# A change to a kernel

A Trainium2 kernel in raw Bass. Each change is traced through the code before it is run; then its result is given, and at the end why.

## The inputs

From the reference program:

~~~python
kernel_name = 'mk_xattn_ffn_d1_seqx_r4_0a30d2'
~~~

The reference program's inputs, by name, type and shape:

~~~text
x: float32 [128, 128, 256]
ctx_1024: float32 [128, 128, 256]
L0_xattn_wq: float32 [256, 256]
L0_xattn_wk: float32 [256, 256]
L0_xattn_wv: float32 [256, 256]
L0_xattn_wo: float32 [256, 256]
L0_ffn_W_in: float32 [256, 1024]
L0_ffn_b_in: float32 [1024]
L0_ffn_W_out: float32 [1024, 256]
L0_ffn_b_out: float32 [256]
~~~

## The kernel

This version passes the check below. Parts that the changes do not touch are left out, as marked.

~~~python
from contextlib import ExitStack
import concourse.bass as bass
from concourse import mybir
ALU = mybir.AluOpType
ACT = mybir.ActivationFunctionType
F32 = mybir.dt.float32
F16 = mybir.dt.float16
I16 = mybir.dt.int16
I32 = mybir.dt.int32
U32 = mybir.dt.uint32
AX_X = mybir.AxisListType.X
AX_XY = mybir.AxisListType.XY
RMAX = bass.bass_isa.ReduceOp.max
P = 128
HD = 16
NH = P // HD
NF = P // 2
KTOP = 4
UNROLL = 8
PEELED = 8
LAST = 5
INT16 = 32767.0
INT8 = 127.0
TINY = 1e-8
EPS = 1e-5
OUT_AFTER = (2, 4, 6, 7)
C_DFT = 0
C_INV = C_DFT + P
C_ID = C_INV
C_MASK = C_ID + P
C_IOTA = C_MASK + P
C_LOW = C_IOTA + HD
C_KEEP = C_LOW + 1
C_ALL = C_KEEP + 3
W_UP = 64.0
Q_DOWN = 2.0 ** -22
G_UP = P / 2.0
CORR_UP = W_UP * W_UP * Q_DOWN * G_UP
# ... lines 39 to 42 left out
    table = np.zeros((P, C_ALL), np.float64)
# ... lines 44 to 58 left out
    table[:, C_ID:C_ID + P] = np.eye(P)
    table[:, C_MASK:C_MASK + P] = (t[:, None] % NH) == (t[None, :] % NH)
    table[:, C_IOTA:C_IOTA + HD] = np.arange(HD)
    table[:, C_LOW] = t // NH + P
    keep = (t % NF != 0).astype(np.float64)
    table[:, C_KEEP] = keep * Q_DOWN
    table[:, C_KEEP + 1] = -keep * Q_DOWN
    table[:, C_KEEP + 2] = (1 - keep) * Q_DOWN
    return table.astype(np.float32), inv16
def xattn_ffn_kernel(nc, x, ctx_in, ctx_turned, wq, wk, wv, wo, w_in, b_in, w_out, b_out, table, inv_table, out, x1_dram):
    B, L, D = x.shape
    FF = w_in.shape[0]
    DC = D // P
    FC = FF // P
    PAIRS = B // 2
    QUADS = B // 4
    assert L == P and DC == 2 and (PAIRS - PEELED) % UNROLL == 0 and QUADS % 2 == 0
    x_v = x.rearrange("(n b) l d -> n l b d", b=2)
    c_v = ctx_in.rearrange("(n b) l d -> n l b d", b=2)
# ... lines 78 to 80 left out
    with ExitStack() as ctx:
        def sb(name, shape, dt):
            return ctx.enter_context(nc.sbuf_tensor(name, shape, dt))
        def sem(name):
            return ctx.enter_context(nc.semaphore(name))
# ... lines 86 to 103 left out
        hmax = sb("hmax", [P, QUADS, FC], F32)
# ... lines 105 to 108 left out
        wout_rel = sb("wout_rel", [P, FC], F32)
        z_scale = sb("z_scale", [P, FC], F32)
        one = sb("one", [P, 12], F32)
        x_amax, x_up, h_amax, h_up, y_scale, wo_top, wo_topr, wo_part, xm_part, hm_part = [
            one[:, n:n + 1] for n in range(10)]
        ARENA = 14700
        arena = sb("arena", [P, ARENA], F32)
        at = [0]
        def cut(n, words, shape):
            a = at[0]
            at[0] += n * words
            assert at[0] <= ARENA
            return [arena[:, a + k * words:a + (k + 1) * words].rearrange(shape[0], **shape[1]) for k in range(n)]
        PAIR = ("p (b d) -> p b d", dict(b=2))
        FOUR = ("p (c b l) -> p c b l", dict(c=2, b=2))
# ... lines 124 to 129 left out
        HALVES = ("p (s k) -> p s k", dict(s=2))
# ... lines 131 to 140 left out
        SMALL = ("p (g k) -> p g k", dict(g=4))
# ... lines 142 to 161 left out
        half = cut(1, 2, ("p (b d) -> p b d", dict(b=2)))[0]
        raw = xnt[:, :, :, :, :].rearrange("p n c b l -> p (n c b l)")[:, PAIRS * 512 - 10240:PAIRS * 512]
        w_in_raw = raw[:, 0:2048].rearrange("p (c d) -> p c d", c=FC)
        w_out_raw = raw[:, 2048:4096].rearrange("p (c n) -> p c n", c=FC)
        w_in_i = raw[:, 4096:5120].bitcast(I16).rearrange("p (c d) -> p c d", c=FC)
        w_out_i = raw[:, 5120:6144].bitcast(I16).rearrange("p (c d) -> p c d", c=FC)
        w_in_qt = raw[:, 6144:8192].rearrange("p (c d) -> p c d", c=FC)
        w_attn_raw = raw[:, 8192:10240].rearrange("p (w c n) -> p w c n", w=4, c=DC)
        at = [0]
        xi = cut(1, 512, ("p (k) -> p k", {}))[0].bitcast(I16).rearrange("p (c n t) -> p c n t", c=2, n=2)
        hid = cut(4, 512, ("p (k) -> p k", {}))
        hq = [v.bitcast(I16) for v in cut(2, 256, ("p (k) -> p k", {}))]
        gbuf = [v.bitcast(F16).rearrange("p (s f t) -> p s f t", s=2, f=FC)
                for v in cut(2, FC * 512, ("p (k) -> p k", {}))]
        yq = cut(1, 2048, ("p (m b d) -> p m b d", dict(m=2, b=4)))[0]
        bank = [ctx.enter_context(nc.psum_tensor(f"bank{n}", [P, 512], F32)) for n in range(8)]
        four = lambda n: bank[n][:, :].rearrange("p (c b l) -> p c b l", c=2, b=2)
        freq = lambda n: bank[n][:, :].rearrange("p (c r b f) -> p c r b f", c=2, r=2, b=2)
        pair = lambda n: bank[n][:, :].rearrange("p (b d) -> p b d", b=2)
        names = """const_in direct_in weights_in w_in_loaded ffn_in w_in_rounded w_in_back w_in_ready
            half_ready p1 p2 rstd1 rstd2 ln1 ln1_stats ln2_stats front_cf front_fx
            cf_out fx_out v_done k_done q_done vt_out q_out q_patched terms_done sums_done inv_done
            sc_top hd_done top_done shift_done exp_done w16_done wrep_done mt_done mt_out ot_done
            ot_out ot_low fx_low cf_low sum_high cs_ready ct_high ct_ready w_high w_split y_done x1_done xn1_done xnt_done xnt_out xmax_part x_chain w_chain ln_chain
            wo_chain sc_chain xmax_all xmax_done x_scale wtop_all xi_done xhi_done xlo_done b_mm
            b_gelu b_max hmax_part hmax_all h_scale c_mm c_gelu c_hq c_hi c_lo c_y c_x1b
            c_out""".split()
        S = {n: sem("s_" + n) for n in names}
        s_x_in = [sem(f"s_x_in{n}") for n in range(UNROLL)]
        s_t_in = sem("s_t_in")
        s_c_in = [sem(f"s_c_in{n}") for n in range(2)]
        s_x1_st = sem("s_x1_st")
        s_x1_ld = [sem(f"s_x1_ld{n}") for n in range(2)]
        s_out = [sem(f"s_out{n}") for n in range(2)]
        def wait(eng, s, n):
            if isinstance(n, int) and n <= 0:
                return
            eng.wait_ge(s, n)
        def upto(n):
            return min(n, PAIRS) if isinstance(n, int) else n
        s_passed = sem("s_passed")
        def wait_apart(eng, s, n):
            eng.wait_ge(s, n)
            if not isinstance(n, int):
                eng.sem_inc(s_passed, 1)
        def steps(eng, step, last=LAST):
            for t in range(PEELED):
                step(t, t % UNROLL)
            with eng.Fori(PEELED // UNROLL, PAIRS // UNROLL) as j:
                for k in range(UNROLL):
                    step(j * UNROLL + k, k)
            for t in range(PAIRS, PAIRS + last):
                step(t, t % UNROLL)
        def active(t, lagged):
            if isinstance(t, int):
                return 0 <= t - lagged < PAIRS
            return True
        def landed(t, n):
            return 16 * (t // 2 + 1) if isinstance(t, int) else (t - n % 2) * 8 + 16
        block = ctx.enter_context(nc.Block())
        @block.sync
        def _(sp):
            sp.dma_start(w_in_raw, w_in.rearrange("(c p) d -> p c d", p=P)).then_inc(S["w_in_loaded"], 16)
            sp.dma_start(cst[:, :], table).then_inc(S["const_in"], 16)
            sp.dma_start(w_out_raw, w_out.rearrange("(c p) n -> p c n", p=P)).then_inc(S["ffn_in"], 16)
            def rows(v, p):
                if isinstance(p, int):
                    return v[p]
                names = "abcde"[:len(v.shape) - 1]
                return v[(bass.ds(p, 1),) + (slice(None),) * (len(v.shape) - 1)].rearrange(
                    f"n {' '.join(names)} -> (n {names[0]}) {' '.join(names[1:])}")
            def load_x(t, n):
                wait(sp, S["x1_done"], t - (UNROLL - 1))
                sp.dma_start(xin[n], rows(x_v, t)).then_inc(s_x_in[n], 16)
            def load_context(t, n):
                wait(sp, S["front_cf"], t - 1)
                sp.dma_start(cin[n % 2], rows(c_v, t)).then_inc(s_c_in[n % 2], 16)
            def load_turned(p):
                wait(sp, S["ct_ready"], p)
                sp.dma_start(cturn, rows(ctx_turned, p)).then_inc(s_t_in, 16)
            load_x(0, 0)
            load_context(0, 0)
            for n, w in enumerate((wq, wv, wo, wk)):
                sp.dma_start(w_attn_raw[:, n, :, :], w.rearrange("(c p) n -> p c n", p=P)).then_inc(S["weights_in"], 16)
            sp.dma_start(inv16[:, :, :, :], inv_table).then_inc(S["direct_in"], 16)
            load_x(1, 1)
            load_context(1, 1)
            sp.dma_start(b_in_sb[:, :], b_in.rearrange("(c p) -> p c", p=P), allow_slow_non_contiguous=True).then_inc(S["ffn_in"], 16)
            sp.dma_start(b_out_sb[:, :], b_out.rearrange("(a n) -> a n", a=1).broadcast_to([P, D])).then_inc(S["ffn_in"], 16)
            def step(t, n):
                if active(t, 0) and not (isinstance(t, int) and t < 2):
                    load_x(t, n)
                if active(t, 1) and not (isinstance(t, int) and t < 3):
                    load_context(t - 1, n - 1)
                if active(t, LAST + 1):
                    p = t - (LAST + 1)
                    wait(sp, S["x1_done"], p + 1)
                    sp.dma_start(rows(x1_v, p), x1).then_inc(s_x1_st, 16)
                if active(t, 2):
                    load_turned(t - 2)
            steps(sp, step, LAST + 1)
            sp.wait_ge(s_x1_st, 16 * PAIRS)
            sp.wait_ge(S["rstd2"], PAIRS)
            sp.wait_ge(S["xnt_out"], PAIRS)
            def load_x1(q, m):
                wait(sp, s_out[m], 16 * ((q - m) // 2) if isinstance(q, int) else (q - m) * 8)
                sp.dma_start(yq[:, m, :, :], rows(x1_q, q)).then_inc(s_x1_ld[m], 16)
            def store(q, m):
                wait(sp, S["c_out"], q + 1)
                sp.dma_start(rows(out_q, q), yq[:, m, :, :]).then_inc(s_out[m], 16)
            load_x1(0, 0)
            load_x1(1, 1)
            with sp.Fori(0, QUADS // 2 - 1) as i:
                for m in range(2):
                    store(i * 2 + m, m)
                    load_x1(i * 2 + (m + 2), m)
            store(QUADS - 2, 0)
            store(QUADS - 1, 1)
            for m in range(2):
                sp.wait_ge(s_out[m], 16 * (QUADS // 2))
        @block.tensor
        def _(pe):
            pe.wait_ge(S["const_in"], 16)
            pe.wait_ge(S["w_in_rounded"], 1)
# ... lines 286 to 292 left out
            PARTS = ((0, 0), (1, 0), (0, 1))
            def dft_context(p, n):
                m = n % 2
                wait(pe, s_c_in[m], landed(p, n))
                wait(pe, S["cf_low"], p)
                for c in range(DC):
                    for b in range(2):
                        last = nc.tensor.matmul(freq(1)[:, c, :, b, :], cin[m][:, b, c * P:(c + 1) * P], dft, start=True, stop=True)
                last.then_inc(S["front_cf"], 1)
            def dft_norm(p, n):
                m = n % 2
                wait(pe, S["ln1"], p + 1)
                wait(pe, S["fx_low"], p)
                for c in range(DC):
                    for b in range(2):
                        last = nc.tensor.matmul(freq(2)[:, c, :, b, :], xn[:, b, c * P:(c + 1) * P], dft, start=True, stop=True)
                last.then_inc(S["front_fx"], 1)
            def project_k(p):
                wait(pe, S["cf_low"], p + 1)
                wait(pe, S["terms_done"], p)
                for r in range(2):
                    for c in range(DC):
                        for n, (i, j) in enumerate(PARTS):
                            last = nc.tensor.matmul(bank[3][:, r * D:(r + 1) * D], cf16[:, i, c, r, :], w16[:, j, 3, c, :],
                                                    start=c == 0 and n == 0, stop=c == DC - 1 and n == 2)
                last.then_inc(S["k_done"], 1)
# ... lines 319 to 336 left out
            def mixing(p):
                wait(pe, S["wrep_done"], p + 1)
                wait(pe, S["x1_done"], p)
                for c in range(DC):
                    for b in range(2):
                        last = nc.tensor.transpose(four(0)[:, c, b, :], wrep[:, 2 * c + b, :, :].rearrange("p r h -> p (r h)"), ident)
                last.then_inc(S["mt_done"], 1)
            def turn_ln2(p, n):
                wait(pe, S["xn1_done"], p + 1)
                wait(pe, S["ot_out"], upto(p + 2))
                for c in range(DC):
                    for b in range(2):
                        last = nc.tensor.transpose(four(7)[:, c, b, :], xn1[:, b, c * P:(c + 1) * P], ident)
                last.then_inc(S["xnt_done"], 1)
            def attend(p, n):
                wait(pe, S["mt_out"], p + 1)
                wait(pe, S["vt_out"], p + 1)
                wait(pe, S["xnt_out"], p - 1)
                for c in range(DC):
                    for b in range(2):
                        last = nc.tensor.matmul(four(7)[:, c, b, :], vt[n % 2][:, c, b, :], mt[:, c, b, :], start=True, stop=True)
                last.then_inc(S["ot_done"], 1)
# ... lines 359 to 397 left out
            steps(pe, step)
            pe.wait_ge(S["top_done"], PAIRS)
            pe.wait_ge(S["x1_done"], PAIRS)
            pe.wait_ge(S["xnt_out"], PAIRS)
            def hidden(q, f, b):
                for s in range(2):
                    for c in range(DC):
                        rhs = xq[:, bass.ds(q, 1), s, c, :].rearrange("p q t -> p (q t)")
                        last = nc.tensor.matmul(bank[b][:, :], win16[:, c, f * P:(f + 1) * P], rhs,
                                                start=s == 0 and c == 0, stop=s == 1 and c == DC - 1)
                return last
            with pe.Fori(0, QUADS) as q:
                pe.wait_ge(S["xlo_done"], q + 1)
                for f in range(FC):
                    pe.wait_ge(S["b_gelu"], q * FC + (f + 1))
                    hidden(q, f, f).then_inc(S["b_mm"], 1)
            pe.wait_ge(S["b_gelu"], (QUADS + 1) * FC)
            def output(q, m, tchunk):
                wait(pe, S["c_out"], q)
                for f in range(FC):
                    wait(pe, S["c_lo"], q * FC + (f + 1))
                    for s in range(2):
                        last = nc.tensor.matmul(bank[4 + tchunk][:, 0:D], gbuf[m][:, s, f, tchunk * P:(tchunk + 1) * P],
                                                wout16[:, f, :], start=f == 0 and s == 0, stop=f == FC - 1 and s == 1)
                last.then_inc(S["c_y"], 1)
            def quad(q, m, has_hidden, has_output):
                for f in range(FC):
                    if has_hidden:
                        wait(pe, S["c_gelu"], q * FC + (f - 3))
                        hidden(q, f, f % 4).then_inc(S["c_mm"], 1)
                    if has_output and f in OUT_AFTER:
                        output(q - 1, 1 - m, OUT_AFTER.index(f))
            quad(0, 0, True, False)
            quad(1, 1, True, True)
            with pe.Fori(1, QUADS // 2) as i:
                quad(i * 2, 0, True, True)
                quad(i * 2 + 1, 1, True, True)
            quad(QUADS, 0, False, True)
        @block.scalar
        def _(act):
            def copy(dst, src, done):
                nc.scalar.activation(dst, src, ACT.Copy).then_inc(S[done], 1)
            act.wait_ge(S["weights_in"], 64)
            nc.scalar.activation(w16[:, 0], w_attn_raw, ACT.Copy, scale=W_UP).then_inc(S["w_high"], 1)
            for f in range(FC // 2):
                act.wait_ge(S["w_in_back"], f + 1)
                last = nc.scalar.activation(win16[:, :, f * P:(f + 1) * P], bank[f][:, 0:D].rearrange("p (c e) -> p c e", c=DC), ACT.Copy)
            last.then_inc(S["w_in_ready"], 1)
            act.wait_ge(S["w_in_ready"], 2)
            def normalize(dst, src, rs, nm, done):
                for b in range(2):
                    last = nc.scalar.activation(dst[:, b, :], src[:, b, :], ACT.Identity, bias=nm[:, b, :], scale=rs[:, b, :])
                last.then_inc(S[done], 1)
            def step(t, n):
                if active(t, 3):
                    p, m = t - 3, (n - 3) % 2
                    act.wait_ge(S["shift_done"], p + 1)
                    wait(act, S["w16_done"], p - 1)
                    nc.scalar.activation(ex[m], shift, ACT.Exp, scale=1.0 / CORR_UP).then_inc(S["exp_done"], 1)
                if active(t, 1):
                    p = t - 1
# ... lines 459 to 469 left out
                if active(t, 3):
                    p, m = t - 3, (n - 3) % 2
                    act.wait_ge(S["v_done"], p + 1)
                    wait(act, S["ot_done"], p - 1)
                    nc.scalar.activation(vt[m].rearrange("p c b l -> p (c b l)"), bank[6][:, :], ACT.Copy, scale=1.0 / W_UP).then_inc(S["vt_out"], 1)
                if active(t, 2):
                    p, m = t - 2, n % 2
# ... lines 477 to 479 left out
                if active(t, 1):
# ... lines 481 to 484 left out
                    nc.scalar.activation(qs[:, 1, :], bank[4][:, D:2 * D], ACT.Copy, scale=keep)
                    nc.scalar.activation(qs[:, 2, :], bank[4][:, 0:D], ACT.Copy, scale=minus_keep).then_inc(S["q_out"], 1)
                if active(t, 5):
                    p, m = t - 5, (n - 5) % 2
                    act.wait_ge(S["rstd2"], p + 1)
                    wait(act, S["xmax_part"], p)
                    wait(act, S["xnt_done"], p)
# ... lines 492 to 510 left out
                    act.wait_ge(S["xnt_done"], p + 1)
                    dst = xnt[:, p, :, :, :] if isinstance(p, int) else xnt[:, bass.ds(p, 1), :, :, :].rearrange("p n c b l -> p (n c) b l")
                    copy(dst, four(7), "xnt_out")
            steps(act, step)
            act.wait_ge(S["x_scale"], 1)
            def gelu(dst, b, f, done):
                nc.scalar.activation(dst, bank[b][:, :], ACT.Gelu, bias=b_in_sb[:, f:f + 1],
                                     scale=z_scale[:, f:f + 1]).then_inc(S[done], 1)
            act.nop().then_inc(S["b_gelu"], FC)
            def first(q):
                for f in range(FC):
                    act.wait_ge(S["b_mm"], q * FC + (f + 1))
                    act.wait_ge(S["b_max"], q * FC + (f + 1))
                    gelu(hid[f % 4], f, f, "b_gelu")
            first(0)
            with act.Fori(1, QUADS) as q:
                first(q)
            act.wait_ge(S["h_scale"], 1)
            def quad(q):
                for f in range(FC):
                    act.wait_ge(S["c_mm"], q * FC + (f + 1))
                    wait(act, S["c_hq"], q * FC + (f - 3))
                    gelu(hid[f % 4], f % 4, f, "c_gelu")
            quad(0)
            with act.Fori(1, QUADS) as q:
                quad(q)
        @block.gpsimd
        def _(pool):
            pool.wait_ge(S["wo_chain"], 1)
            nc.gpsimd.partition_all_reduce(wo_top, wo_part, P, RMAX).then_inc(S["wtop_all"], 1)
            pool.wait_ge(S["w_in_ready"], 2)
            nc.gpsimd.memset(half, -0.5).then_inc(S["half_ready"], 1)
            pool.wait_ge(S["half_ready"], 1)
            def rstd(p, m, mv, rs, nm, stats, chain, taken, done):
                pool.wait_ge(S[stats], p + 1)
                wait_apart(pool, S[stats], p + 1)
                if not isinstance(p, int) or p > 1:
                    wait_apart(pool, S[taken], p - 1)
                nc.gpsimd.tensor_scalar(nm[m], mv[m][:, :, 0:1], -1.0, None, ALU.mult)
                nc.gpsimd.tensor_scalar(rs[m], mv[m][:, :, 1:2], EPS, None, ALU.add).then_inc(S[chain], 1)
                pool.wait_ge(S[chain], p * 2 + 1)
                nc.gpsimd.tensor_tensor(rs[m], rs[m], half, ALU.pow).then_inc(S[chain], 1)
                pool.wait_ge(S[chain], p * 2 + 2)
                nc.gpsimd.tensor_tensor(nm[m], nm[m], rs[m], ALU.mult).then_inc(S[done], 1)
            def step(t, n):
                if active(t, 2):
                    p = t - 2
                    pool.wait_ge(S["terms_done"], p + 1)
                    wait(pool, S["cs_ready"], p)
                    nc.gpsimd.tensor_tensor(csum, prod[:, :, 0, :], prod[:, :, 1, :], ALU.add).then_inc(S["sums_done"], 1)
                if active(t, 2):
                    p = t - 2
                    pool.wait_ge(S["sum_high"], p + 1)
                    nc.gpsimd.tensor_tensor(cs16[:, 1], csum, cs16[:, 0], ALU.subtract).then_inc(S["cs_ready"], 1)
                if active(t, 5):
                    rstd(t - 5, (n - 5) % 2, mv2, rs2, nm2, "ln2_stats", "p2", "xn1_done", "rstd2")
                if active(t, 0):
                    rstd(t, n % 2, mv1, rs1, nm1, "ln1_stats", "p1", "ln1", "rstd1")
                if active(t, 4):
                    pool.wait_ge(S["ot_out"], t - 4 + 1)
                    nc.gpsimd.tensor_tensor(ot16[:, 1], ot32, ot16[:, 0], ALU.subtract).then_inc(S["ot_low"], 1)
                if active(t, 2):
                    p, m = t - 2, n % 2
                    pool.wait_ge(S["ct_high"], p + 1)
                    nc.gpsimd.tensor_tensor(ct16[:, 1], cturn, ct16[:, 0], ALU.subtract).then_inc(S["ct_ready"], 1)
            steps(pool, step)
            pool.wait_ge(S["sc_chain"], 1)
            nc.gpsimd.partition_all_reduce(x_amax, xm_part, P, RMAX).then_inc(S["xmax_all"], 1)
            pool.wait_ge(S["hmax_part"], 1)
            nc.gpsimd.partition_all_reduce(h_amax, hm_part, P, RMAX).then_inc(S["hmax_all"], 1)
            def bias(q, m):
                wait(pool, s_x1_ld[m], 16 * ((q - m) // 2 + 1) if isinstance(q, int) else (q - m) * 8 + 16)
                nc.gpsimd.tensor_tensor(yq[:, m, :, :], yq[:, m, :, :], b_out_sb[:, :].unsqueeze(1).broadcast_to([P, 4, D]),
                                        ALU.add).then_inc(S["c_x1b"], 1)
            with pool.Fori(0, QUADS // 2) as i:
                bias(i * 2, 0)
                bias(i * 2 + 1, 1)
        @block.vector
        def _(dve):
            V = nc.vector
            chain = [0]
            def link(ins):
                chain[0] += 1
                ins.then_inc(S["w_chain"], 1)
                dve.wait_ge(S["w_chain"], chain[0])
            def round_rows(raw, top_, up, ints):
                link(V.tensor_reduce(top_[:, :], raw, AX_X, ALU.max, apply_absolute_value=True))
                link(V.tensor_scalar(top_[:, :], top_[:, :], TINY, None, ALU.max))
                link(V.reciprocal(up[:, :], top_[:, :]))
                link(V.tensor_scalar(up[:, :], up[:, :], INT8, None, ALU.mult))
                link(V.tensor_tensor(ints, raw, up[:, :].unsqueeze(2).broadcast_to([P, FC, D]), ALU.mult))
# ... lines 602 to 605 left out
            flat = lambda v: v.rearrange("p w c n -> p (w c n)")
            V.scalar_tensor_tensor(flat(w16[:, 1]), flat(w_attn_raw), W_UP, flat(w16[:, 0]), ALU.mult, ALU.subtract).then_inc(S["w_split"], 1)
            dve.wait_ge(S["ffn_in"], 48)
            round_rows(w_out_raw, wout_max, wout_up, w_out_i)
            V.tensor_copy(wout16[:, :, :], w_out_i)
            V.tensor_reduce(wo_part, wout_max[:, :], AX_X, ALU.max).then_inc(S["wo_chain"], 1)
            for f in range(FC // 2, FC):
                dve.wait_ge(S["w_in_back"], f + 1)
# ... lines 614 to 619 left out
            def statistics1(t, n):
                wait(dve, s_x_in[n], 16 * (t // UNROLL + 1) if isinstance(t, int) else (t - n) * (16 // UNROLL) + 16)
                wait(dve, S["ln1_stats"], t)
                for b in range(2):
                    last = V.bn_stats(st1[:, b, :], xin[n][:, b, :])
                last.then_inc(S["ln_chain"], 1)
            def moments1(t, n):
                m = n % 2
                wait_apart(dve, S["ln_chain"], t + 1)
                if not isinstance(t, int) or t > 1:
                    wait_apart(dve, S["rstd1"], t - 1)
                for b in range(2):
                    last = V.bn_aggr(mv1[m][:, b, :], st1[:, b, :])
                last.then_inc(S["ln1_stats"], 1)
            def spread(p, n):
                m = n % 2
                dve.wait_ge(S["hd_done"], p + 1)
                V.tensor_tensor(hot, cst[:, C_IOTA:C_IOTA + HD].unsqueeze(1).unsqueeze(3).broadcast_to([P, 4, HD, KTOP]),
                                head_dim_i.unsqueeze(2).broadcast_to([P, 4, HD, KTOP]), ALU.is_equal).then_inc(S["w_chain"], 1)
                dve.wait_ge(S["exp_done"], p + 1)
                V.tensor_reduce(ssum[:, :, 0:1], ex[m], AX_X, ALU.add).then_inc(S["w_chain"], 1)
            def select(p, n):
                m = n % 2
                dve.wait_ge(S["w_chain"], p * 5 + (base + 1))
                V.tensor_tensor(hot, hot, ex[m].unsqueeze(2).broadcast_to([P, 4, HD, KTOP]), ALU.mult).then_inc(S["w_chain"], 1)
                dve.wait_ge(S["w_chain"], p * 5 + (base + 2))
                V.reciprocal(rsum[:, :, 0:1], ssum[:, :, 0:1]).then_inc(S["w_chain"], 1)
                dve.wait_ge(S["w_chain"], p * 5 + (base + 3))
                wait(dve, S["wrep_done"], p)
                V.tensor_reduce(wmix, hot, AX_X, ALU.add).then_inc(S["w_chain"], 1)
            def weigh(p):
                dve.wait_ge(S["w_chain"], p * 5 + (base + 5))
                V.tensor_tensor(wmix, wmix, rsum[:, :, 0:1].broadcast_to([P, 4, HD]), ALU.mult).then_inc(S["w16_done"], 1)
            def mix_out(p):
                dve.wait_ge(S["mt_done"], p + 1)
                wait(dve, S["ot_done"], p)
                V.tensor_tensor(mt.rearrange("p c b l -> p (c b) l"), four(0).rearrange("p c b l -> p (c b) l"),
                                mask.unsqueeze(1).broadcast_to([P, 4, P]), ALU.mult).then_inc(S["mt_out"], 1)
            def take_low(dst, src, high, ready, done, p):
                dve.wait_ge(S[ready], p + 1)
                V.tensor_tensor(dst, src, high, ALU.subtract).then_inc(S[done], 1)
            def patch_q(p):
                dve.wait_ge(S["q_out"], p + 1)
                V.scalar_tensor_tensor(qs[:, 2, :], bank[4][:, D:2 * D], drop, qs[:, 2, :], ALU.mult, ALU.add).then_inc(S["q_patched"], 1)
            def products(p):
                dve.wait_ge(S["k_done"], p + 1)
                wait(dve, S["cs_ready"], p)
                ps = bank[3][:, :].rearrange("p (r e) -> p r e", r=2)
                V.tensor_tensor(prod[:, 0, :, :], qs[:, 0:2, :], ps, ALU.mult)
                dve.wait_ge(S["q_patched"], p + 1)
                V.tensor_tensor(prod[:, 1, :, :], qs[:, 1:3, :], ps, ALU.mult).then_inc(S["terms_done"], 1)
            def residual(p, n):
                dve.wait_ge(S["y_done"], p + 1)
                wait(dve, s_x1_st, p * 16)
                wait(dve, S["xn1_done"], p)
                V.scalar_tensor_tensor(x1, pair(0), 1.0 / W_UP, xin[n], ALU.mult, ALU.add).then_inc(S["x1_done"], 1)
            def statistics2(p):
                dve.wait_ge(S["x1_done"], p + 1)
                wait(dve, S["ln2_stats"], p)
                for b in range(2):
                    last = V.bn_stats(st2[:, b, :], x1[:, b, :])
                last.then_inc(S["x_chain"], 1)
            def moments2(p, n):
                m = n % 2
                wait_apart(dve, S["x_chain"], p + 1)
                if not isinstance(p, int) or p > 1:
                    wait_apart(dve, S["rstd2"], p - 1)
                for b in range(2):
                    last = V.bn_aggr(mv2[m][:, b, :], st2[:, b, :])
                last.then_inc(S["ln2_stats"], 1)
            def magnitude(p, n):
                wait_apart(dve, S["xn1_done"], p + 1)
                V.tensor_reduce(xmax[:, bass.ds(p, 1)], xn1, AX_XY, ALU.max, apply_absolute_value=True).then_inc(S["xmax_part"], 1)
            def top_values(p, n):
                m = n % 2
                wait_apart(dve, S["inv_done"], p + 1)
                for g in range(4):
                    last = V.max(top[m][:, g, :], four(5)[:, g // 2, g % 2, :])
                last.then_inc(S["sc_top"], 1)
            def top_places(p, n):
                m = n % 2
                dve.wait_ge(S["sc_top"], p * 2 + 1)
                wait(dve, S["exp_done"], p)
                V.tensor_tensor(shift, top[m][:, :, 0:KTOP], top[m][:, :, 0:1].broadcast_to([P, 4, KTOP]), ALU.subtract).then_inc(S["shift_done"], 1)
                for g in range(4):
                    last = V.max_index(lag[m][:, g, :], top[m][:, g, :], four(5)[:, g // 2, g % 2, :])
                last.then_inc(S["top_done"], 1)
            def negate_lags(p, n):
                m = n % 2
                dve.wait_ge(S["top_done"], p + 1)
                V.scalar_tensor_tensor(head_dim_i, lag[m][:, :, 0:KTOP], -1.0, low.unsqueeze(1).broadcast_to([P, 4, KTOP]),
                                       ALU.mult, ALU.add).then_inc(S["sc_top"], 1)
            def head_lags(p):
                dve.wait_ge(S["sc_top"], p * 2 + 2)
                V.tensor_scalar(head_dim_i, head_dim_i, HD - 1, None, ALU.bitwise_and).then_inc(S["hd_done"], 1)
            base = chain[0]
            def step(t, n):
                if active(t, 1):
                    take_low(cf16[:, 1].rearrange("p c r k -> p (c r k)"), bank[1][:, :],
                             cf16[:, 0].rearrange("p c r k -> p (c r k)"), "cf_out", "cf_low", t - 1)
                if active(t, 5):
                    residual(t - 5, (n - 5) % UNROLL)
                if active(t, 3):
                    head_lags(t - 3)
                if active(t, 1):
                    take_low(fx16[:, 1].rearrange("p c r k -> p (c r k)"), bank[2][:, :],
                             fx16[:, 0].rearrange("p c r k -> p (c r k)"), "fx_out", "fx_low", t - 1)
                if active(t, 5):
                    statistics2(t - 5)
                if active(t, 3):
                    spread(t - 3, n - 3)
                if active(t, 5):
                    moments2(t - 5, n - 5)
                if active(t, 4):
                    mix_out(t - 4)
                if active(t, 3):
                    select(t - 3, n - 3)
                if active(t, 0):
                    statistics1(t, n)
                if active(t, 3):
                    weigh(t - 3)
                if active(t, 0):
                    moments1(t, n)
                if active(t, 1):
                    patch_q(t - 1)
                if active(t, 2):
                    top_values(t - 2, n - 2)
                if active(t, 5):
                    magnitude(t - 5, n - 5)
                if active(t, 2):
                    top_places(t - 2, n - 2)
                if active(t, 1):
                    products(t - 1)
                if active(t, 2):
                    negate_lags(t - 2, n - 2)
            steps(dve, step)
            sc = [0]
            def then(ins):
                sc[0] += 1
                ins.then_inc(S["sc_chain"], 1)
                dve.wait_ge(S["sc_chain"], sc[0])
            dve.wait_ge(S["xmax_part"], PAIRS)
            then(V.tensor_reduce(xm_part, xmax[:, :], AX_X, ALU.max))
            dve.wait_ge(S["xmax_all"], 1)
            then(V.tensor_scalar(x_amax, x_amax, TINY, None, ALU.max))
            then(V.reciprocal(x_up, x_amax))
            then(V.tensor_scalar(x_up, x_up, INT16, None, ALU.mult))
            then(V.tensor_scalar(z_scale[:, :], win_max[:, :], x_amax, 1.0 / INT8, ALU.mult, ALU.mult))
            V.tensor_scalar(z_scale[:, :], z_scale[:, :], 1.0 / INT16, None, ALU.mult).then_inc(S["x_scale"], 1)
            def round_x(q):
                src = xnt[:, bass.ds(q * 2, 2), :, :, :].rearrange("p n c b l -> p c n (b l)")
                wait(dve, S["xlo_done"], q)
                V.tensor_scalar(xi, src, x_up, None, ALU.mult).then_inc(S["xi_done"], 1)
                dve.wait_ge(S["xi_done"], q + 1)
                V.tensor_copy(xq[:, bass.ds(q, 1), 0, :, :].rearrange("p q c t -> p (q c t)"),
                              xi.rearrange("p c n t -> p (c n t)")).then_inc(S["xhi_done"], 1)
                dve.wait_ge(S["xhi_done"], q + 1)
                V.tensor_tensor(xq[:, bass.ds(q, 1), 1, :, :].rearrange("p q c t -> p (q c t)"),
                                xi.rearrange("p c n t -> p (c n t)"),
                                xq[:, bass.ds(q, 1), 0, :, :].rearrange("p q c t -> p (q c t)"),
                                ALU.subtract).then_inc(S["xlo_done"], 1)
            dve.wait_ge(S["xnt_out"], PAIRS)
            round_x(0)
            V.engine_nop().then_inc(S["b_max"], 4)
            def largest(q):
                for f in range(FC):
                    dve.wait_ge(S["b_gelu"], q * FC + (f + 1 + FC))
                    V.tensor_reduce(hmax[:, bass.ds(q, 1), f], hid[f % 4], AX_X, ALU.max, apply_absolute_value=True).then_inc(S["b_max"], 1)
            with dve.Fori(0, QUADS - 1) as q:
                round_x(q + 1)
                largest(q)
            largest(QUADS - 1)
            dve.wait_ge(S["b_max"], 4 + QUADS * FC)
            V.tensor_reduce(hm_part, hmax[:, :, :], AX_XY, ALU.max).then_inc(S["hmax_part"], 1)
            dve.wait_ge(S["hmax_all"], 1)
            then(V.tensor_scalar(h_amax, h_amax, TINY, None, ALU.max))
            then(V.reciprocal(h_up, h_amax))
            then(V.tensor_scalar(y_scale, h_amax, wo_top, 1.0 / INT8, ALU.mult, ALU.mult))
            then(V.tensor_scalar(y_scale, y_scale, 1.0 / INT16, None, ALU.mult))
            V.tensor_scalar(h_up, h_up, INT16, None, ALU.mult).then_inc(S["h_scale"], 1)
            dve.wait_ge(S["h_scale"], 1)
            def round_h(q, m):
                for f in range(FC):
                    dve.wait_ge(S["c_gelu"], q * FC + (f + 1))
                    V.tensor_scalar(hq[f % 2], hid[f % 4], h_up, None, ALU.mult).then_inc(S["c_hq"], 1)
                    if f == 0:
                        wait(dve, S["c_y"], (q - 1) * 4)
                    dve.wait_ge(S["c_hq"], q * FC + (f + 1))
                    V.tensor_scalar(gbuf[m][:, 0, f, :], hq[f % 2], wout_rel[:, f:f + 1], None, ALU.mult).then_inc(S["c_hi"], 1)
                    dve.wait_ge(S["c_hi"], q * FC + (f + 1))
                    V.scalar_tensor_tensor(gbuf[m][:, 1, f, :], hq[f % 2], wout_rel[:, f:f + 1], gbuf[m][:, 0, f, :],
                                           ALU.mult, ALU.subtract).then_inc(S["c_lo"], 1)
            def finish(q, m):
                dve.wait_ge(S["c_x1b"], q + 1)
                for k in range(4):
                    dve.wait_ge(S["c_y"], q * 4 + (k + 1))
                    last = V.scalar_tensor_tensor(yq[:, m, k, :], bank[4 + k][:, 0:D], y_scale, yq[:, m, k, :], ALU.mult, ALU.add)
                last.then_inc(S["c_out"], 1)
            dve.wait_ge(s_x1_st, 16 * PAIRS)
            round_h(0, 0)
            round_h(1, 1)
            finish(0, 0)
            with dve.Fori(1, QUADS // 2) as i:
                round_h(i * 2, 0)
                finish(i * 2 - 1, 1)
                round_h(i * 2 + 1, 1)
                finish(i * 2, 0)
            finish(QUADS - 1, 1)
_INS = ["x", "ctx_1024", "ctx_turned", "L0_xattn_wq", "L0_xattn_wk", "L0_xattn_wv", "L0_xattn_wo",
        "L0_ffn_W_in", "L0_ffn_b_in", "L0_ffn_W_out", "L0_ffn_b_out"]
def kernel(**inputs):
    import numpy as _np
    import concourse.bacc as _bacc
    from concourse import mybir as _mybir
    from concourse.bass_utils import run_bass_kernel_spmd as _run
    nc = _bacc.Bacc("TRN2", target_bir_lowering=False, num_devices=1)
    arrays, args = {}, []
    c = _np.asarray(inputs["ctx_1024"])
    turned = c.reshape(c.shape[0] // 2, 2, P, 2, P).transpose(0, 4, 3, 1, 2).reshape(-1, P, 2, 2 * P)
    inputs = dict(inputs, ctx_turned=turned)
    for name in _INS:
        a = _np.asarray(inputs[name])
        if name.endswith("W_in"):
            a = a.T
        if name[-2:] in ("wq", "wk", "wv"):
            a = a.reshape(2 * P, NH, 2, HD).transpose(0, 2, 3, 1).reshape(a.shape)
        a = _np.ascontiguousarray(a)
        arrays[f"in_{name}"] = a
        args.append(nc.dram_tensor(f"in_{name}", a.shape, _mybir.dt.from_np(a.dtype), kind="ExternalInput").ap())
    for name, table in zip(("table", "inverse_table"), constants()):
        arrays[name] = table
        args.append(nc.dram_tensor(name, table.shape, _mybir.dt.from_np(table.dtype), kind="ExternalInput").ap())
    shape = inputs["x"].shape
    args.append(nc.dram_tensor("out_0", shape, _mybir.dt.float32, kind="ExternalOutput").ap())
    args.append(nc.dram_tensor("x1_scratch", shape, _mybir.dt.float32, kind="Internal").ap())
    xattn_ffn_kernel(nc, *args)
    return _run(nc, [arrays], core_ids=[0]).results[0]["out_0"]
~~~

## The check

Each version is built for the chip and then run in the instruction-level simulator with its race detector on. The run must end, and the outputs must be finite and agree with the reference within bounds. A version can fail by a data race, a semaphore race, a deadlock, NaN or inf, wrong values, a read of memory that it has not written, or a refusal by the build. The simulator fills memory that was never written with NaN and refuses most reads of bytes that still belong to an earlier tile.

## Change 1, to the kernel above

~~~diff
--- before.py
+++ after.py
@@ -23,7 +23,9 @@
 INT8 = 127.0
 TINY = 1e-8
 EPS = 1e-5
-OUT_AFTER = (2, 4, 6, 7)
+SAVED = 3
+FINISH_AT = 5
+OUT_AFTER = (SAVED + 1, SAVED + 2, SAVED + 3, SAVED + 4)
 C_DFT = 0
 C_INV = C_DFT + P
 C_ID = C_INV
@@ -65,7 +67,7 @@
     table[:, C_KEEP + 1] = -keep * Q_DOWN
     table[:, C_KEEP + 2] = (1 - keep) * Q_DOWN
     return table.astype(np.float32), inv16
-def xattn_ffn_kernel(nc, x, ctx_in, ctx_turned, wq, wk, wv, wo, w_in, b_in, w_out, b_out, table, inv_table, out, x1_dram):
+def xattn_ffn_kernel(nc, x, ctx_in, ctx_turned, wq, wk, wv, wo, w_in, b_in, w_out, b_out, table, inv_table, out, x1_dram, h_dram):
     B, L, D = x.shape
     FF = w_in.shape[0]
     DC = D // P
@@ -168,11 +170,12 @@
         w_in_qt = raw[:, 6144:8192].rearrange("p (c d) -> p c d", c=FC)
         w_attn_raw = raw[:, 8192:10240].rearrange("p (w c n) -> p w c n", w=4, c=DC)
         at = [0]
-        xi = cut(1, 512, ("p (k) -> p k", {}))[0].bitcast(I16).rearrange("p (c n t) -> p c n t", c=2, n=2)
-        hid = cut(4, 512, ("p (k) -> p k", {}))
-        hq = [v.bitcast(I16) for v in cut(2, 256, ("p (k) -> p k", {}))]
-        gbuf = [v.bitcast(F16).rearrange("p (s f t) -> p s f t", s=2, f=FC)
-                for v in cut(2, FC * 512, ("p (k) -> p k", {}))]
+        hidden_in = cut(1, SAVED * 512, ("p (f t) -> p f t", dict(f=SAVED)))[0]
+        xi = hidden_in[:, 0, :].bitcast(I16).rearrange("p (c n t) -> p c n t", c=2, n=2)
+        hid = cut(2, 512, ("p (k) -> p k", {}))
+        hq = [v.bitcast(I16) for v in cut(4, 256, ("p (k) -> p k", {}))]
+        halls = cut(2, FC * 512, ("p (f t) -> p f t", dict(f=FC)))
+        gbuf = [v.rearrange("p f t -> p (f t)").bitcast(F16).rearrange("p (s f t) -> p s f t", s=2, f=FC) for v in halls]
         yq = cut(1, 2048, ("p (m b d) -> p m b d", dict(m=2, b=4)))[0]
         bank = [ctx.enter_context(nc.psum_tensor(f"bank{n}", [P, 512], F32)) for n in range(8)]
         four = lambda n: bank[n][:, :].rearrange("p (c b l) -> p c b l", c=2, b=2)
@@ -192,6 +195,8 @@
         s_c_in = [sem(f"s_c_in{n}") for n in range(2)]
         s_x1_st = sem("s_x1_st")
         s_x1_ld = [sem(f"s_x1_ld{n}") for n in range(2)]
+        s_h_st = [sem(f"s_h_st{n}") for n in range(2)]
+        s_h_ld = sem("s_h_ld")
         s_out = [sem(f"s_out{n}") for n in range(2)]
         def wait(eng, s, n):
             if isinstance(n, int) and n <= 0:
@@ -218,6 +223,7 @@
             return True
         def landed(t, n):
             return 16 * (t // 2 + 1) if isinstance(t, int) else (t - n % 2) * 8 + 16
+        NEW = FC - SAVED
         block = ctx.enter_context(nc.Block())
         @block.sync
         def _(sp):
@@ -261,18 +267,31 @@
                     load_turned(t - 2)
             steps(sp, step, LAST + 1)
             sp.wait_ge(s_x1_st, 16 * PAIRS)
-            sp.wait_ge(S["rstd2"], PAIRS)
-            sp.wait_ge(S["xnt_out"], PAIRS)
+            def store_hidden(q, m):
+                sp.wait_ge(S["b_gelu"], q * FC + (FC + SAVED))
+                sp.dma_start(rows(h_dram, q), halls[m][:, 0:SAVED, :].rearrange("p f t -> p (f t)")).then_inc(s_h_st[m], 16)
+            with sp.Fori(0, QUADS // 2) as i:
+                for m in range(2):
+                    store_hidden(i * 2 + m, m)
+            for m in range(2):
+                sp.wait_ge(s_h_st[m], 16 * (QUADS // 2))
+            def load_hidden(q):
+                wait(sp, S["c_hq"], (q - 1) * FC + SAVED)
+                sp.dma_start(hidden_in.rearrange("p f t -> p (f t)"), rows(h_dram, q)).then_inc(s_h_ld, 16)
             def load_x1(q, m):
                 wait(sp, s_out[m], 16 * ((q - m) // 2) if isinstance(q, int) else (q - m) * 8)
                 sp.dma_start(yq[:, m, :, :], rows(x1_q, q)).then_inc(s_x1_ld[m], 16)
             def store(q, m):
-                wait(sp, S["c_out"], q + 1)
+                wait(sp, S["c_out"], (q + 1) * 4)
                 sp.dma_start(rows(out_q, q), yq[:, m, :, :]).then_inc(s_out[m], 16)
+            sp.wait_ge(S["xlo_done"], QUADS)
+            load_hidden(0)
             load_x1(0, 0)
             load_x1(1, 1)
+            load_hidden(1)
             with sp.Fori(0, QUADS // 2 - 1) as i:
                 for m in range(2):
+                    load_hidden(i * 2 + (m + 2))
                     store(i * 2 + m, m)
                     load_x1(i * 2 + (m + 2), m)
             store(QUADS - 2, 0)
@@ -413,18 +432,21 @@
                     hidden(q, f, f).then_inc(S["b_mm"], 1)
             pe.wait_ge(S["b_gelu"], (QUADS + 1) * FC)
             def output(q, m, tchunk):
-                wait(pe, S["c_out"], q)
+                wait(pe, S["c_out"], (q - 1) * 4 + (tchunk + 1))
                 for f in range(FC):
                     wait(pe, S["c_lo"], q * FC + (f + 1))
                     for s in range(2):
                         last = nc.tensor.matmul(bank[4 + tchunk][:, 0:D], gbuf[m][:, s, f, tchunk * P:(tchunk + 1) * P],
                                                 wout16[:, f, :], start=f == 0 and s == 0, stop=f == FC - 1 and s == 1)
                 last.then_inc(S["c_y"], 1)
+            def last_in_bank(k):
+                return max(n for n in range(NEW) if n % 4 == k % 4)
             def quad(q, m, has_hidden, has_output):
-                for f in range(FC):
+                for f in range(SAVED, FC):
+                    k = f - SAVED
                     if has_hidden:
-                        wait(pe, S["c_gelu"], q * FC + (f - 3))
-                        hidden(q, f, f % 4).then_inc(S["c_mm"], 1)
+                        wait(pe, S["c_gelu"], q * NEW + (k - 3) if k > 3 else (q - 1) * NEW + (last_in_bank(k) + 1))
+                        hidden(q, f, k % 4).then_inc(S["c_mm"], 1)
                     if has_output and f in OUT_AFTER:
                         output(q - 1, 1 - m, OUT_AFTER.index(f))
             quad(0, 0, True, False)
@@ -517,23 +539,41 @@
                 nc.scalar.activation(dst, bank[b][:, :], ACT.Gelu, bias=b_in_sb[:, f:f + 1],
                                      scale=z_scale[:, f:f + 1]).then_inc(S[done], 1)
             act.nop().then_inc(S["b_gelu"], FC)
-            def first(q):
+            def first(q, m):
                 for f in range(FC):
                     act.wait_ge(S["b_mm"], q * FC + (f + 1))
-                    act.wait_ge(S["b_max"], q * FC + (f + 1))
-                    gelu(hid[f % 4], f, f, "b_gelu")
-            first(0)
-            with act.Fori(1, QUADS) as q:
-                first(q)
+                    wait(act, S["b_max"], (q - 2) * FC + (f + 1))
+                    if f == 0:
+                        wait(act, s_h_st[m], 16 * ((q - m) // 2) if isinstance(q, int) else (q - m) * 8)
+                    gelu(halls[m][:, f, :], f, f, "b_gelu")
+            first(0, 0)
+            first(1, 1)
+            with act.Fori(1, QUADS // 2) as i:
+                first(i * 2, 0)
+                first(i * 2 + 1, 1)
             act.wait_ge(S["h_scale"], 1)
-            def quad(q):
-                for f in range(FC):
-                    act.wait_ge(S["c_mm"], q * FC + (f + 1))
-                    wait(act, S["c_hq"], q * FC + (f - 3))
-                    gelu(hid[f % 4], f % 4, f, "c_gelu")
-            quad(0)
-            with act.Fori(1, QUADS) as q:
-                quad(q)
+            def to_int(q, f, src):
+                wait(act, S["c_lo"], q * FC + (f - 3))
+                nc.scalar.activation(hq[f % 4], src, ACT.Copy, scale=h_up).then_inc(S["c_hq"], 1)
+            def quad(q, m):
+                act.wait_ge(s_h_ld, q * 16 + 16)
+                for f in range(SAVED):
+                    to_int(q, f, hidden_in[:, f, :])
+                for f in range(SAVED, FC):
+                    k = f - SAVED
+                    act.wait_ge(S["c_mm"], q * NEW + (k + 1))
+                    wait(act, S["c_hq"], q * FC + (f - 1) if k > 1 else (q - 1) * FC + (FC - 1 + k))
+                    gelu(hid[(m * NEW + k) % 2], k % 4, f, "c_gelu")
+                    if k > 0:
+                        act.wait_ge(S["c_gelu"], q * NEW + k)
+                        to_int(q, f - 1, hid[(m * NEW + k - 1) % 2])
+                act.wait_ge(S["c_gelu"], q * NEW + NEW)
+                to_int(q, FC - 1, hid[(m * NEW + NEW - 1) % 2])
+            quad(0, 0)
+            quad(1, 1)
+            with act.Fori(1, QUADS // 2) as i:
+                quad(i * 2, 0)
+                quad(i * 2 + 1, 1)
         @block.gpsimd
         def _(pool):
             pool.wait_ge(S["wo_chain"], 1)
@@ -721,25 +761,25 @@
                     residual(t - 5, (n - 5) % UNROLL)
                 if active(t, 3):
                     head_lags(t - 3)
+                if active(t, 5):
+                    statistics2(t - 5)
                 if active(t, 1):
                     take_low(fx16[:, 1].rearrange("p c r k -> p (c r k)"), bank[2][:, :],
                              fx16[:, 0].rearrange("p c r k -> p (c r k)"), "fx_out", "fx_low", t - 1)
-                if active(t, 5):
-                    statistics2(t - 5)
-                if active(t, 3):
-                    spread(t - 3, n - 3)
                 if active(t, 5):
                     moments2(t - 5, n - 5)
                 if active(t, 4):
                     mix_out(t - 4)
                 if active(t, 3):
-                    select(t - 3, n - 3)
+                    spread(t - 3, n - 3)
                 if active(t, 0):
                     statistics1(t, n)
                 if active(t, 3):
-                    weigh(t - 3)
+                    select(t - 3, n - 3)
                 if active(t, 0):
                     moments1(t, n)
+                if active(t, 3):
+                    weigh(t - 3)
                 if active(t, 1):
                     patch_q(t - 1)
                 if active(t, 2):
@@ -759,6 +799,7 @@
                 ins.then_inc(S["sc_chain"], 1)
                 dve.wait_ge(S["sc_chain"], sc[0])
             dve.wait_ge(S["xmax_part"], PAIRS)
+            dve.wait_ge(s_x1_st, 16 * PAIRS)
             then(V.tensor_reduce(xm_part, xmax[:, :], AX_X, ALU.max))
             dve.wait_ge(S["xmax_all"], 1)
             then(V.tensor_scalar(x_amax, x_amax, TINY, None, ALU.max))
@@ -780,16 +821,22 @@
                                 ALU.subtract).then_inc(S["xlo_done"], 1)
             dve.wait_ge(S["xnt_out"], PAIRS)
             round_x(0)
-            V.engine_nop().then_inc(S["b_max"], 4)
-            def largest(q):
+            def largest(q, m):
                 for f in range(FC):
                     dve.wait_ge(S["b_gelu"], q * FC + (f + 1 + FC))
-                    V.tensor_reduce(hmax[:, bass.ds(q, 1), f], hid[f % 4], AX_X, ALU.max, apply_absolute_value=True).then_inc(S["b_max"], 1)
-            with dve.Fori(0, QUADS - 1) as q:
-                round_x(q + 1)
-                largest(q)
-            largest(QUADS - 1)
-            dve.wait_ge(S["b_max"], 4 + QUADS * FC)
+                    V.tensor_reduce(hmax[:, bass.ds(q, 1), f], halls[m][:, f, :], AX_X, ALU.max,
+                                    apply_absolute_value=True).then_inc(S["b_max"], 1)
+            with dve.Fori(0, QUADS // 2 - 1) as i:
+                round_x(i * 2 + 1)
+                largest(i * 2, 0)
+                round_x(i * 2 + 2)
+                largest(i * 2 + 1, 1)
+            round_x(QUADS - 1)
+            largest(QUADS - 2, 0)
+            largest(QUADS - 1, 1)
+            for m in range(2):
+                dve.wait_ge(s_h_st[m], 16 * (QUADS // 2))
+            dve.wait_ge(S["b_max"], QUADS * FC)
             V.tensor_reduce(hm_part, hmax[:, :, :], AX_XY, ALU.max).then_inc(S["hmax_part"], 1)
             dve.wait_ge(S["hmax_all"], 1)
             then(V.tensor_scalar(h_amax, h_amax, TINY, None, ALU.max))
@@ -798,33 +845,38 @@
             then(V.tensor_scalar(y_scale, y_scale, 1.0 / INT16, None, ALU.mult))
             V.tensor_scalar(h_up, h_up, INT16, None, ALU.mult).then_inc(S["h_scale"], 1)
             dve.wait_ge(S["h_scale"], 1)
-            def round_h(q, m):
-                for f in range(FC):
-                    dve.wait_ge(S["c_gelu"], q * FC + (f + 1))
-                    V.tensor_scalar(hq[f % 2], hid[f % 4], h_up, None, ALU.mult).then_inc(S["c_hq"], 1)
+            def round_h(q, m, has_output=True):
+                def high(f):
+                    dve.wait_ge(S["c_hq"], q * FC + (f + 1))
                     if f == 0:
                         wait(dve, S["c_y"], (q - 1) * 4)
-                    dve.wait_ge(S["c_hq"], q * FC + (f + 1))
-                    V.tensor_scalar(gbuf[m][:, 0, f, :], hq[f % 2], wout_rel[:, f:f + 1], None, ALU.mult).then_inc(S["c_hi"], 1)
+                    V.tensor_scalar(gbuf[m][:, 0, f, :], hq[f % 4], wout_rel[:, f:f + 1], None, ALU.mult).then_inc(S["c_hi"], 1)
+                def rest(f):
                     dve.wait_ge(S["c_hi"], q * FC + (f + 1))
-                    V.scalar_tensor_tensor(gbuf[m][:, 1, f, :], hq[f % 2], wout_rel[:, f:f + 1], gbuf[m][:, 0, f, :],
+                    V.scalar_tensor_tensor(gbuf[m][:, 1, f, :], hq[f % 4], wout_rel[:, f:f + 1], gbuf[m][:, 0, f, :],
                                            ALU.mult, ALU.subtract).then_inc(S["c_lo"], 1)
-            def finish(q, m):
-                dve.wait_ge(S["c_x1b"], q + 1)
-                for k in range(4):
-                    dve.wait_ge(S["c_y"], q * 4 + (k + 1))
-                    last = V.scalar_tensor_tensor(yq[:, m, k, :], bank[4 + k][:, 0:D], y_scale, yq[:, m, k, :], ALU.mult, ALU.add)
-                last.then_inc(S["c_out"], 1)
-            dve.wait_ge(s_x1_st, 16 * PAIRS)
-            round_h(0, 0)
+                high(0)
+                for f in range(1, FC):
+                    high(f)
+                    rest(f - 1)
+                    if has_output and f >= FINISH_AT and f - FINISH_AT < 3:
+                        finish(q - 1, 1 - m, f - FINISH_AT)
+                rest(FC - 1)
+                if has_output:
+                    finish(q - 1, 1 - m, 3)
+            def finish(q, m, k):
+                if k == 0:
+                    dve.wait_ge(S["c_x1b"], q + 1)
+                dve.wait_ge(S["c_y"], q * 4 + (k + 1))
+                V.scalar_tensor_tensor(yq[:, m, k, :], bank[4 + k][:, 0:D], y_scale, yq[:, m, k, :],
+                                       ALU.mult, ALU.add).then_inc(S["c_out"], 1)
+            round_h(0, 0, False)
             round_h(1, 1)
-            finish(0, 0)
             with dve.Fori(1, QUADS // 2) as i:
                 round_h(i * 2, 0)
-                finish(i * 2 - 1, 1)
                 round_h(i * 2 + 1, 1)
-                finish(i * 2, 0)
-            finish(QUADS - 1, 1)
+            for k in range(4):
+                finish(QUADS - 1, 1, k)
 _INS = ["x", "ctx_1024", "ctx_turned", "L0_xattn_wq", "L0_xattn_wk", "L0_xattn_wv", "L0_xattn_wo",
         "L0_ffn_W_in", "L0_ffn_b_in", "L0_ffn_W_out", "L0_ffn_b_out"]
 def kernel(**inputs):
@@ -852,5 +904,6 @@
     shape = inputs["x"].shape
     args.append(nc.dram_tensor("out_0", shape, _mybir.dt.float32, kind="ExternalOutput").ap())
     args.append(nc.dram_tensor("x1_scratch", shape, _mybir.dt.float32, kind="Internal").ap())
+    args.append(nc.dram_tensor("hidden_scratch", (shape[0] // 4, P, SAVED * 4 * P), _mybir.dt.float32, kind="Internal").ap())
     xattn_ffn_kernel(nc, *args)
     return _run(nc, [arrays], core_ids=[0]).results[0]["out_0"]
~~~

### Trace

1. The diff in order.
 - Constants: `SAVED = 3`, `FINISH_AT = 5`, `OUT_AFTER` becomes (4, 5, 6, 7).
 - Signature: `h_dram` added; `kernel` adds "hidden_scratch".
 - Arena: `hidden_in` (with `xi` inside), `hid` 4→2, `hq` 2→4, `halls` aliasing `gbuf`.
 - Semaphores `s_h_st[2]`, `s_h_ld`; `NEW`.
 - SP: waits on `rstd2` and `xnt_out` replaced; `store_hidden`, `load_hidden`; `c_out` counted by four.
 - PE: `output` waits per bank; `quad` computes only f = 3..7.
 - ACT: `first` writes `halls`; `to_int` writes `hq`.
 - DVE: step order; an `s_x1_st` wait moved up; `largest`, `round_h` and `finish` rewritten; the nop on `b_max` removed.

2. Shapes and space. `w_in_raw` has 2048 words for FC * 256, so FC = 8, NEW = 5. The arena takes 1536 + 1024 + 1024 + 8192 + 2048 = 13824 words, against the 14700 that the assert allows. `xi` takes 512 words = 1024 int16 = 2*2*256. `hidden_scratch` is (QUADS, 128, 1536); `rows` turns one quad into 128 x 1536, which matches `halls[m][:, 0:3, :]`. Three semaphores join about a hundred. The shapes hold.

3. DVE step order. Does `w_chain` still count right? Its five increments per pair are two in `spread` and three in `select`; `weigh` waits for base + 5. The order is still spread, select, weigh, and what moved between them uses `ln_chain` and `ln1_stats`. `moments1` still follows `statistics1` through `ln_chain`, and `moments2` follows `statistics2` through `x_chain`.

4. Can the new order deadlock? `statistics1(t)` now precedes `select(t-3)`. Its load needs `x1_done` >= t-7 and SP's earlier steps, which need nothing from DVE step t. `moments1(t)` needs `rstd1` >= t-1, from pool step t-2. `mix_out(t-4)` now precedes `spread(t-3)`, whose outputs only DVE reads. `mixing(t-4)` needs `x1_done` >= t-4, given by `residual(t-5)`, still ahead. Parts of the PE and ACT steps and the phase-one cuts are left out; no printed line makes a cycle.

5. The arena changes use. ACT now writes `halls` (words 2560 to 10752) right after `x_scale`. Can the x1 store DMA still be reading there? DVE runs `dve.wait_ge(s_x1_st, 16 * PAIRS)` before the chain leading to `x_scale`. Pool's earlier results are consumed by PE or ACT before `x1_done`/`xmax_part`, and PE passes `top_done`, `x1_done` and `xnt_out` before `b_mm`, on which ACT waits. The removed SP waits on `rstd2` and `xnt_out` are implied by `xlo_done` >= QUADS: DVE waited for `xnt_out` and `xmax_part` first. Closed.

6. Phase B, `halls`. ACT q=0 and q=1: the `b_max` targets are at most 0 and skipped; the buffers are fresh. q=2, f=0: `b_max` >= 1, so `largest(0)` read slice 0, and `s_h_st[0]` >= 16, so store 0 landed. q=3: `b_max` >= 9, `s_h_st[1]` >= 16. `store_hidden(q)` waits for 8q + 11; with the nop's 8 that means three gelus of quad q. Store q+2 cannot issue before store q has landed, because gelu(q+2, 0) waits for it, so no partial count can mix.

7. Does `largest` cover each quad? The loop's first trip does `round_x(1)`, largest 0, `round_x(2)`, largest 1; the last does Q-3, Q-4, Q-2, Q-3; the tail does `round_x(Q-1)`, largest Q-2, Q-1. All are covered, and PE for q needs `xlo_done` q+1. The final `b_max` target QUADS * 8 matches the removed nop.

8. Aliases into phase C. DVE writes `gbuf` over `halls` after waiting for all of `s_h_st` and `b_max`. `load_hidden(0)` overwrites `xi` after `xlo_done` QUADS. The DRAM loads follow full counts of `s_h_st`; the Trainium skill's DMA page says only the full increment means the data landed, and SP waits for it. `load_hidden(q)` waits for `c_hq` 8q - 5, that is `to_int(q-1, 2)`, which itself followed `s_h_ld` 16q. So only one load is in flight.

9. Banks in phase C. `hidden` for k=0 waits `c_gelu` (q-1)*5 + 5 (bank 0 last held k=4); k=1,2,3 wait for +2,+3,+4; k=4 waits 5q + 1. Each names the last reader. Output chunk t waits for `c_out` 4(q-1) + t + 1, exactly the `finish` of that bank. At q=0 the `b_gelu` wait (QUADS+1)*8 frees all eight banks. The Trainium skill's PSUM page makes a same-bank overlap of two engines an error; these waits exclude it.

10. `hid` and `hq`. m=0 puts k=0..4 in 0,1,0,1,0; m=1 in 1,0,1,0,1. m=1, k=0 overwrites hid[1], last read for f=6 of the quad before: the target 8(q-1) + 7 is that. k=1 needs f=7: target 8(q-1) + 8. k=2 needs f=3: 8q + 4. Going back to m=0 is symmetric. `to_int` waits for `c_gelu` after each producer. `hq[f % 4]` waits for `c_lo` 8q + f - 3, the `rest` of f-4. DVE waits `c_hq` for each high; `rest` waits `c_hi`.

11. Is `to_int` legal? SBUF fp32 in, int16 SBUF out, `h_up` as a [P, 1] scale after `h_scale`. `ACT.Copy` with a scale named `keep` is used already. Does ScalarE round to int16 as VectorE does? The Trainium skill does not say; truncation would cost at most one part in 32767 of the maximum, and the low term takes up the same integer, so the error stays small.

12. Deadlock in phase C. `round_h(1)` f=5 needs `c_y` 1: PE issues output(0, 0) after hidden(1, f=4), which needs old banks only and `c_lo` 8. f=6 and f=7 need outputs after hidden f=5 and f=6; the final finish needs output 3 after hidden f=7, k=4, needing gelu(1, k=0), which needs `c_hq` 7. `to_int(1, 3)` needs `c_lo` 8, given by `round_h(0)`. For a middle quad, `to_int(q, 3)` needs `rest(7)` of q-1, behind output(q-2, 2), which PE issued in quad q-1. No cycle.

13. SP order: load_hidden(2) (`c_hq` 11), store(0) (`c_out` 4), load_x1(2). load_hidden(3) needs `c_hq` 19, hence `c_lo` 15, in `round_h(1)`, independent of store(1). finish(3) sits in `round_h(4)`, after load_x1(3) can issue behind `c_out` 8 from `round_h(2)`. The last loop trip loads QUADS-1; the two stores remain. `quad(QUADS, 0, False, True)` feeds the last four `finish` calls. `gbuf[m]` is rewritten after `c_y` 4(q-1), the outputs of q-2.

14. Weighing. The riskiest new access is ACT writing `halls` over the old arena while x1 stores may be in flight; the moved `s_x1_st` wait closes it, and `s_h_st` closes the later reuse. What remains open is int16 output on ScalarE and the unprinted cuts. The forecast is a pass.

Verdict before the run: it passes the check (chance of passing: 85 in 100).

### Result

The version passed the check.

## Why change 1 passed

A near version failed with a data race:

~~~text
PsumBankConflict: PSUM bank conflict (core 0): DVE READ(bank5) and the earlier PE WRITE(bank5) both use PSUM bank 5, partitions 0-31, and nothing orders them: the earlier instruction is PE instruction #6282 and engine DVE is only synchronized with PE instructions through #6248.
Prior Instruction I-2383 :  PE Matmult out=[dt.float32@bank5_set:[[512, 128], [1, 256]]] in=[dt.float16@wout16_set+1024:[[2048, 128], [1, 256]], dt.float16@arena_set+21504:[[29400, 128], [1, 128]]] start_tensor_calc=False stop_tensor_calc=False tile_size=(128, 128) tile_position=(0, 0) 
[cut]
~~~

From that version to this one (the hunks that bear on the fault; one other is left out):

~~~diff
--- before.py
+++ after.py
@@ -434,17 +434,18 @@
             def output(q, m, tchunk):
                 wait(pe, S["c_out"], (q - 1) * 4 + (tchunk + 1))
-                dst = bank[5 + tchunk // 2][:, (tchunk % 2) * D:(tchunk % 2 + 1) * D]
                 for f in range(FC):
                     wait(pe, S["c_lo"], q * FC + (f + 1))
                     for s in range(2):
-                        last = nc.tensor.matmul(dst, gbuf[m][:, s, f, tchunk * P:(tchunk + 1) * P],
+                        last = nc.tensor.matmul(bank[4 + tchunk][:, 0:D], gbuf[m][:, s, f, tchunk * P:(tchunk + 1) * P],
                                                 wout16[:, f, :], start=f == 0 and s == 0, stop=f == FC - 1 and s == 1)
                 last.then_inc(S["c_y"], 1)
+            def last_in_bank(k):
+                return max(n for n in range(NEW) if n % 4 == k % 4)
             def quad(q, m, has_hidden, has_output):
                 for f in range(SAVED, FC):
                     k = f - SAVED
                     if has_hidden:
-                        wait(pe, S["c_gelu"], (q - 1) * NEW + (k + 1))
-                        hidden(q, f, k).then_inc(S["c_mm"], 1)
+                        wait(pe, S["c_gelu"], q * NEW + (k - 3) if k > 3 else (q - 1) * NEW + (last_in_bank(k) + 1))
+                        hidden(q, f, k % 4).then_inc(S["c_mm"], 1)
                     if has_output and f in OUT_AFTER:
                         output(q - 1, 1 - m, OUT_AFTER.index(f))
@@ -868,5 +869,5 @@
                     dve.wait_ge(S["c_x1b"], q + 1)
                 dve.wait_ge(S["c_y"], q * 4 + (k + 1))
-                V.scalar_tensor_tensor(yq[:, m, k, :], bank[5 + k // 2][:, (k % 2) * D:(k % 2 + 1) * D], y_scale, yq[:, m, k, :],
+                V.scalar_tensor_tensor(yq[:, m, k, :], bank[4 + k][:, 0:D], y_scale, yq[:, m, k, :],
                                        ALU.mult, ALU.add).then_inc(S["c_out"], 1)
             round_h(0, 0, False)
~~~

The easiest break is a PSUM bank shared by PE and DVE in the output phase. In the passing version `bank[4 + tchunk][:, 0:D]` gives each chunk its own bank. The wait `(q - 1) * 4 + (tchunk + 1)` on `c_out` then names the last earlier DVE read of that bank in the output phase, and `c_y` at `q * 4 + (k + 1)` orders the read behind the write.

The near version had the same counts but put chunks 0 and 1 in bank 5 (`bank[5 + tchunk // 2]`). On `c_out`, `output(q, m, 0)` waited only for the older quad's `finish` of k=0. DVE then read bank 5 for k=1 while PE could already write chunk 0 of the next quad.

The message names a DVE read and a PE write of bank 5. If its offsets count elements, `wout16_set+1024` is f=4 and `arena_set+21504` is m=1, s=1, f=4, chunk 0. The two agree on f, so that pair is likely. Disjoint columns do not help: the Trainium skill's PSUM page counts a collision per bank and 32-partition quadrant, and the message applies the same rule.

The other half of the fit is `k % 4`, which confines `hidden` to banks 0 to 3. There, for k up to 3, `last_in_bank(k) + 1` waits for the last gelu that read the bank, and for k=4 `q * NEW + (k - 3)` does.

The trace in hindsight. The forecast was right. Step 9 decided it: it matched each chunk's `c_out` count to "exactly the `finish` of that bank" and matched `hidden` with its last gelu.
Step 5 is false: "`halls` (words 2560 to 10752)". Before it come 1536 + 1024 + 1024 = 3584 words, so `halls` spans 3584 to 11776; the conclusion is unaffected.
The pass settles, for this check, the int16 output on ScalarE left open in step 11; rounding on a chip is not run. Steps 4 and 5 rested partly on left-out lines, and the pass shows no deadlock or race there in the simulator.

To carry over. When per-chunk semaphore counts guard PSUM reuse, check that each chunk has a bank to itself; if two chunks share a bank and 32-partition quadrant, the waits must order each write there with the readers of both.
